# A change to a kernel

A Trainium2 kernel in Tile for eight cores. Each change is traced through the code before it is run; then its result is given, and at the end why.

## The inputs

From the reference program:

~~~python
kernel_name = 'mk_prb_d1_jaxref_r8_66ae17'
_drawn_inputs = setup_float32
def setup_float32(seed: int=0):
    np.random.seed(seed)
    _w = jnp.asarray
    def _L0_attn_setup():
        import jax, jax.numpy as jnp
        import numpy as np
        HIDDEN = 256
        HEADS = 16
        HEAD_DIM = HIDDEN // HEADS
        NEG = -10000000000.0
        key = jax.random.key(0)
        k1, k2, k3 = jax.random.split(key, 3)
        x = jax.random.normal(k1, (2, 256, HIDDEN), dtype=jnp.float32)
        w_qkv = jax.random.normal(k2, (HIDDEN, 3 * HIDDEN), dtype=jnp.float32) / np.sqrt(HIDDEN)
        w_out = jax.random.normal(k3, (HIDDEN, HIDDEN), dtype=jnp.float32) / np.sqrt(HIDDEN)
        return {'x': x, 'w_qkv': w_qkv, 'w_out': w_out}
    _L0_attn_in = _L0_attn_setup()
    def _L0_ffn_setup():
        import jax, jax.numpy as jnp
        import numpy as np
        BF16 = jnp.bfloat16
        E4M3 = jnp.float8_e4m3fn
        FEATURES = 256
        HIDDEN = 1024
        B, S = (4, 256)
        def _qdot(x, w, out_dtype=BF16):
            return jnp.dot(x.astype(E4M3), w.astype(E4M3), preferred_element_type=out_dtype)
        key = jax.random.key(0)
        k1, k2, k3 = jax.random.split(key, 3)
        x = jax.random.normal(k1, (B, S, FEATURES), dtype=BF16)
        w_gating = jax.random.normal(k2, (2, FEATURES, HIDDEN), dtype=jnp.float32) / np.sqrt(FEATURES)
        w_linear = jax.random.normal(k3, (HIDDEN, FEATURES), dtype=jnp.float32) / np.sqrt(HIDDEN)
        return {'x': x, 'w_gating': w_gating, 'w_linear': w_linear}
    _L0_ffn_in = _L0_ffn_setup()
    _d = {'L0_attn_x': _L0_attn_in['x'], 'L0_attn_w_qkv': _L0_attn_in['w_qkv'], 'L0_attn_w_out': _L0_attn_in['w_out'], 'L0_ffn_w_gating': _L0_ffn_in['w_gating'], 'L0_ffn_w_linear': _L0_ffn_in['w_linear']}
    _x0 = _d['L0_attn_x']
    _d['L0_attn_x'] = jax.random.normal(jax.random.fold_in(jax.random.key(0), 1), (16, 256, 256), dtype=_x0.dtype)
    del _x0
    return _d
def setup_float32(seed=0):
    import zlib
    import numpy as np
    out = dict(_drawn_inputs(seed))
    spreads = {}
    factors = {}
    for name, (base, spread) in spreads.items():
        noise = np.random.default_rng([zlib.crc32(name.encode()), seed]).standard_normal(out[name].shape)
        drawn = base * np.exp(spread * noise) if base else spread * noise
        out[name] = jnp.asarray(drawn.astype(out[name].dtype))
    for name, factor in factors.items():
        out[name] = (out[name] * factor).astype(out[name].dtype)
    return out
def setup_inputs():
    return {k: jnp.asarray(v).astype(jnp.bfloat16) for k, v in setup_float32(0).items()}
~~~

## The kernel

This version passes the check below.

~~~python
import contextlib
import math
from concourse import mybir
from concourse.libnrt import (
    PhysicalAddress,
    get_dma_mask_from_physical,
    logical_to_physical_core_id,
)
from concourse.masks import make_identity
ACT = mybir.ActivationFunctionType
ALU = mybir.AluOpType
ENG = mybir.EngineType
BF = mybir.dt.bfloat16
F16 = mybir.dt.float16
F32 = mybir.dt.float32
I16 = mybir.dt.int16
I32 = mybir.dt.int32
GRID = 1.5 * 2.0**30
DOWN, UP = 2.0**-8, 2.0**8
ALL8 = ("core_a", "core_b", "hbm")
def input_shard_spec():
    return {
        "L0_attn_x": (ALL8, None, None),
        "L0_ffn_w_gating": (None, None, ALL8),
        "L0_ffn_w_linear": (ALL8, None),
    }
def kernel(tc, ins, outs):
    nc = tc.nc
    x, w_qkv, w_out = ins["L0_attn_x"], ins["L0_attn_w_qkv"], ins["L0_attn_w_out"]
    w_gat, w_lin = ins["L0_ffn_w_gating"], ins["L0_ffn_w_linear"]
    out = outs[0]
    groups = [list(range(8))]
    def grid(o, i):
        nc.vector.tensor_scalar(out=o, in0=i, scalar1=GRID, scalar2=GRID, op0=ALU.add, op1=ALU.subtract)
    def scale(eng, o, i, s):
        eng.tensor_scalar(out=o, in0=i, scalar1=s, scalar2=None, op0=ALU.mult)
    with contextlib.ExitStack() as es:
        sb = es.enter_context(tc.sbuf_pool(name="sb", bufs=1))
        wk = es.enter_context(tc.sbuf_pool(name="wk", bufs=2))
        ps = es.enter_context(tc.psum_pool(name="ps", bufs=8))
        xs = [sb.tile([128, 2, 256], BF, name=f"xs{b}") for b in range(2)]
        xr = x.rearrange("b (q p) f -> p b q f", p=128)
        nc.sync.dma_start(out=xs[0][:], in_=xr[:, 0])
        nc.scalar.dma_start(out=xs[1][:], in_=xr[:, 1])
        wsh = sb.tile([128, 6, 128], BF, name="wsh")
        wgr = w_gat.rearrange("g (k p) n -> p g k n", p=128)
        wq = sb.tile([128, 2, 768], BF, name="wq")
        nc.sync.dma_start(out=wq[:], in_=w_qkv.rearrange("(k p) n -> p k n", p=128))
        nc.scalar.dma_start(out=wsh[:, 0:2, :], in_=wgr[:, 1])
        nc.sync.dma_start(out=wsh[:, 2:4, :], in_=wgr[:, 0])
        nc.sync.dma_start(out=wsh[:, 4:6, :], in_=w_lin.rearrange("p (a n) -> p a n", a=2))
        wo = sb.tile([128, 2, 256], BF, name="wo")
        nc.sync.dma_start(out=wo[:], in_=w_out.rearrange("(k p) n -> p k n", p=128))
        es.enter_context(tc.manual_schedule(engines={ENG.PE, ENG.DVE, ENG.Activation, ENG.Pool}))
        nc.scalar.preload_act_table_set("natural_log_exp_and_others")
        epst = sb.tile([128, 1], F32, name="epst")
        nc.vector.memset(epst[:], 1e-5)
        lnd = sb.tile([128, 1], F32, name="lnd")
        nc.vector.memset(lnd[:], math.log(DOWN))
        warm = sb.tile([128, 512], BF, name="warm")
        nc.vector.memset(warm[:], 0.0)
        pidx = sb.tile([128, 1], I32, name="pidx")
        nc.gpsimd.iota(pidx[:], pattern=[[0, 1]], base=0, channel_multiplier=1)
        podd = sb.tile([128, 1], I32, name="podd")
        nc.vector.tensor_scalar(out=podd[:], in0=pidx[:], scalar1=4, scalar2=1,
                                op0=ALU.logical_shift_right, op1=ALU.bitwise_and)
        ident16 = sb.tile([128, 128], F16, name="ident16")
        make_identity(nc, ident16[:])
        mh = [sb.tile([128, 1], F32, name=f"mh{i}") for i in range(2)]
        nc.vector.tensor_copy(out=mh[1][:], in_=podd[:])
        nc.vector.tensor_scalar(out=mh[0][:], in0=mh[1][:], scalar1=-1.0, scalar2=1.0, op0=ALU.mult, op1=ALU.add)
        va = [sb.tile([128, 2, 16, 18], BF, name=f"va{b}") for b in range(2)]
        for b in range(2):
            nc.gpsimd.memset(va[b][:, :, :, 16:18], DOWN)
        ident = sb.tile([128, 128], BF, name="ident")
        nc.gpsimd.tensor_copy(out=ident[:], in_=ident16[:])
        w1 = sb.tile([128, 8, 2, 128], F16, name="w1")
        w2 = sb.tile([128, 8, 4, 128], F16, name="w2")
        land = [sb.tile([128, 8, 256], BF, name=f"land{t}") for t in range(4)]
        res = [sb.tile([128, 256], BF, name=f"res{t}") for t in range(4)]
        cc = es.enter_context(
            tc.collective(replica_groups=groups, shared_outs=[w1[:], w2[:]] + [e[:] for e in land], sems=6)
        )
        def heat(n, w=512):
            pw = ps.tile([128, 512], F32, name="pw", tag="s")
            for _ in range(n):
                nc.tensor.matmul(out=pw[:, 0:w], lhsT=warm[:, 0:128], rhs=warm[:, 0:w], start=True, stop=True)
        xh = [sb.tile([128, 2, 256], F16, name=f"xh{b}") for b in range(2)]
        xnT = [sb.tile([128, 2, 256], F16, name=f"xnT{b}") for b in range(2)]
        xq = [sb.tile([128, 2, 256], F16, name=f"xq{b}") for b in range(2)]
        qT = {(i, b, j): sb.tile([128, 256], BF, name=f"qT{i}{b}{j}") for i in range(2) for b in range(2) for j in range(2)}
        kT = {(b, j): sb.tile([128, 256], BF, name=f"kT{b}{j}") for b in range(2) for j in range(2)}
        mvs = {}
        pts = {}
        def stats(b):
            st = wk.tile([128, 2, 6], F32, name="st")
            mv = wk.tile([128, 2, 2], F32, name="mv")
            rs = wk.tile([128, 2], F32, name="rs")
            for q in range(2):
                nc.vector.bn_stats(out=st[:, q, :], in_=xs[b][:, q, :])
            mvs[b] = (st, mv, rs)
        def moments(b):
            st, mv, rs = mvs[b]
            for q in range(2):
                nc.vector.bn_aggr(out=mv[:, q, :], in_=st[:, q, :])
            nc.scalar.activation(out=rs[:], in_=mv[:, :, 1], func=ACT.Ln, bias=epst[:], scale=1.0)
            nc.scalar.activation(out=rs[:], in_=rs[:], func=ACT.Exp, scale=-0.5, bias=lnd[:])
        def norm(b):
            _, mv, rs = mvs[b]
            for q in range(2):
                nc.vector.tensor_scalar(out=xh[b][:, q, :], in0=xs[b][:, q, :], scalar1=mv[:, q, 0:1],
                                        scalar2=rs[:, q : q + 1], op0=ALU.subtract, op1=ALU.mult)
        def flip(b):
            pts[b] = ps.tile([128, 2, 256], F16, name="pt", tag="s")
            for q in range(2):
                for k in range(2):
                    nc.tensor.transpose(out=pts[b][:, k, q * 128 : (q + 1) * 128],
                                        in_=xh[b][:, q, k * 128 : (k + 1) * 128], identity=ident16[:])
        def qk(b, j):
            pqk = ps.tile([128, 2, 256], F32, name="pqk", tag="s")
            for i, c in enumerate((256, 0)):
                for k in range(2):
                    nc.tensor.matmul(out=pqk[:, i, :], lhsT=wq[:, k, c + 128 * j : c + 128 * j + 128],
                                     rhs=xnT[b][:, k, :], start=(k == 0), stop=(k == 1))
            return pqk
        def qmask(eng, i, b, j, pqk):
            if eng is nc.scalar:
                eng.activation(out=qT[i, b, j][:], in_=pqk[:, 1, :], func=ACT.Copy, scale=mh[i][:])
            else:
                eng.tensor_scalar(out=qT[i, b, j][:], in0=pqk[:, 1, :], scalar1=mh[i][:], scalar2=None, op0=ALU.mult)
        def kcopy(b, j, pqk):
            nc.vector.tensor_copy(out=kT[b, j][:], in_=pqk[:, 0, :])
        def vproj(b):
            pv = ps.tile([128, 2, 256], F32, name="pv", tag="s")
            for u in range(2):
                for k in range(2):
                    nc.tensor.matmul(out=pv[:, u, :], lhsT=xnT[b][:, k, u * 128 : (u + 1) * 128],
                                     rhs=wq[:, k, 512:768], start=(k == 0), stop=(k == 1))
            return pv
        def vcopy(b, pv):
            nc.vector.tensor_copy(out=va[b][:, :, :, 0:16], in_=pv[:].rearrange("p u (h d) -> p u h d", h=16))
        ff1 = [sb.tile([128, 4, 512], BF, name=f"ff1{h}") for h in range(2)]
        attn = [sb.tile([128, 4, 4, 16], BF, name=f"attn{qd}") for qd in range(4)]
        lsum = sb.tile([128, 4, 16], F32, name="lsum")
        Pt = {}
        mask = dict(compare_op=ALU.is_ge, fill=0.0, base=0, channel_multiplier=-1)
        def scores(qd, u):
            P = Pt[qd, u] = wk.tile([128, 2, 512], BF, name=f"P{u}", bufs=4)
            s = [ps.tile([128, 512], F32, name="s", tag="s") for _ in range(2)]
            parts = [(u, h) for h in range(2)] if u < 2 else [(b, h) for b in range(2) for h in range(2)]
            w = 256 if u < 2 else 128
            k0 = 256 - w
            for n, (b, h) in enumerate(parts):
                for i in range(2):
                    p = 2 * qd + i
                    rr = slice(32 * (p % 4), 32 * (p % 4) + 32)
                    nc.tensor.matmul(out=s[i][:, n * w : (n + 1) * w], lhsT=kT[b, p // 4][rr, k0 : k0 + 128],
                                     rhs=qT[h, b, p // 4][rr, k0:256], start=True, stop=True)
            for i in range(2):
                nc.scalar.activation(out=P[:, i, :], in_=s[i][:], func=ACT.Exp, scale=0.25 * UP * UP)
            n = 2 if u < 2 else 4
            d = P[:].rearrange("p i (n q) -> p (i n) q", n=n)[:, :, 0:128]
            nc.gpsimd.affine_select(out=d, in_=d, pattern=[[0, 2 * n], [1, 128]], **mask)
        def weighted(qd):
            P = [Pt.pop((qd, u)) for u in range(3)]
            O = ps.tile([128, 4, 4, 17], F32, name="O", tag="s")
            for b in range(2):
                for i in range(2):
                    for h in range(2):
                        g, hh = 2 * i + h, 4 * qd + 2 * i + h
                        nc.tensor.matmul(out=O[:, 2 * b, g, :], lhsT=P[b][:, i, h * 256 : h * 256 + 128],
                                         rhs=va[b][:, 0, hh, 0:17], start=True, stop=True)
                        nc.tensor.matmul(out=O[:, 2 * b + 1, g, :], lhsT=P[b][:, i, h * 256 + 128 : h * 256 + 256],
                                         rhs=va[b][:, 0, hh, 0:17], start=True, stop=False)
                        c = (2 * b + h) * 128
                        nc.tensor.matmul(out=O[:, 2 * b + 1, g, :], lhsT=P[2][:, i, c : c + 128],
                                         rhs=va[b][:, 1, hh, 0:17], start=False, stop=True)
            rl = lsum[:, :, 4 * qd : 4 * qd + 4]
            nc.vector.reciprocal(out=rl, in_=O[:, :, :, 16])
            nc.vector.tensor_tensor(out=attn[qd][:], in0=O[:, :, :, 0:16],
                                    in1=rl.unsqueeze(3).broadcast_to([128, 4, 4, 16]), op=ALU.mult)
        def up(m):
            pf = ps.tile([128, 512], F32, name="pf", tag="s")
            for b in range(2):
                for k in range(2):
                    nc.tensor.matmul(out=pf[:, b * 256 : (b + 1) * 256], lhsT=w1[:, m, k, :], rhs=xq[b][:, k, :],
                                     start=(k == 0), stop=(k == 1))
            scale(nc.vector, ff1[m // 4][:, m % 4, :], pf[:], UP)
        wh = [sb.tile([128, n, 128], F16, name=f"wh{i}") for i, n in enumerate((2, 4))]
        def share(i, lo, hi, w):
            grid(wh[i][:].bitcast(I16), wh[i][:].bitcast(I16))
            cc.remote_dma_broadcast_einops(w[:], wh[i][:], remote_sem=cc.sems[i], repeat="R p a n -> S p R a n")
        wos = sb.tile([128, 2, 256], BF, name="wos")
        heat(8)
        stats(0)
        moments(0)
        stats(1)
        moments(1)
        norm(0)
        flip(0)
        heat(2)
        norm(1)
        nc.scalar.activation(out=wh[0][:], in_=wsh[:, 0:2, :], func=ACT.Copy, scale=DOWN)
        nc.scalar.activation(out=wh[1][:], in_=wsh[:, 2:6, :], func=ACT.Copy, scale=DOWN)
        nc.vector.tensor_copy(out=xnT[0][:], in_=pts[0][:])
        share(0, 0, 2, w1)
        flip(1)
        p00 = qk(0, 0)
        nc.vector.tensor_copy(out=xnT[1][:], in_=pts[1][:])
        share(1, 2, 6, w2)
        cc.wait_inc(cc.sems[0], 16, acquire=[w1[:]])
        cc.wait_inc(cc.sems[1], 16, acquire=[w2[:]])
        p10 = qk(1, 0)
        kcopy(0, 0, p00)
        qmask(nc.scalar, 0, 0, 0, p00)
        qmask(nc.scalar, 1, 0, 0, p00)
        pv0 = vproj(0)
        kcopy(1, 0, p10)
        qmask(nc.vector, 0, 1, 0, p10)
        qmask(nc.vector, 1, 1, 0, p10)
        vcopy(0, pv0)
        scores(0, 0)
        scores(1, 0)
        pv1 = vproj(1)
        scores(0, 1)
        p01 = qk(0, 1)
        scores(0, 2)
        for b in range(2):
            grid(xq[b][:].bitcast(I16), xnT[b][:].bitcast(I16))
        kcopy(0, 1, p01)
        qmask(nc.vector, 0, 0, 1, p01)
        qmask(nc.vector, 1, 0, 1, p01)
        vcopy(1, pv1)
        p11 = qk(1, 1)
        scores(1, 1)
        kcopy(1, 1, p11)
        qmask(nc.vector, 0, 1, 1, p11)
        qmask(nc.vector, 1, 1, 1, p11)
        up(0)
        scores(1, 2)
        up(1)
        scores(2, 0)
        weighted(0)
        up(2)
        scores(2, 1)
        up(3)
        weighted(1)
        scores(2, 2)
        scale(nc.vector, wos[:], wo[:], DOWN * DOWN)
        up(4)
        scores(3, 2)
        up(5)
        scores(3, 0)
        up(6)
        weighted(2)
        scores(3, 1)
        up(7)
        act = [[sb.tile([128, 4, 128], F16, name=f"act{t}{h}") for h in range(2)] for t in range(4)]
        gl = {}
        def gate(t, h):
            pf = ps.tile([128, 4, 128], F32, name="pg", tag="s")
            for i in range(4):
                for k in range(2):
                    nc.tensor.matmul(out=pf[:, i, :], lhsT=w2[:, 4 * h + i, k, :],
                                     rhs=xq[t // 2][:, k, (t % 2) * 128 : (t % 2) * 128 + 128],
                                     start=(k == 0), stop=(k == 1))
            g = gl[t, h] = wk.tile([128, 4, 128], BF, name="g", bufs=8)
            nc.scalar.activation(out=g[:], in_=pf[:], func=ACT.Gelu_apprx_tanh, scale=UP * UP)
        def glu(t):
            for h in range(2):
                nc.vector.tensor_tensor(out=act[t][h][:], in0=gl[t, h][:], in1=ff1[h][:, :, t * 128 : (t + 1) * 128],
                                        op=ALU.mult)
            for h in range(2):
                grid(act[t][h][:].bitcast(I16), act[t][h][:].bitcast(I16))
        attnT = [sb.tile([128, 512], BF, name=f"attnT{k}") for k in range(2)]
        def turn(k):
            pt = ps.tile([128, 512], BF, name="pt2", tag="s")
            for t in range(4):
                for i in range(2):
                    nc.tensor.transpose(out=pt[64 * i : 64 * i + 64, t * 128 : (t + 1) * 128],
                                        in_=attn[2 * k + i][:, t].rearrange("p h d -> p (h d)"), identity=ident[:])
            nc.vector.tensor_copy(out=attnT[k][:], in_=pt[:])
        py = {}
        def outproj(t):
            py[t] = ps.tile([128, 256], F32, name="py", tag="s")
            for k in range(2):
                nc.tensor.matmul(out=py[t][:], lhsT=attnT[k][:, t * 128 : (t + 1) * 128], rhs=wos[:, k, :],
                                 start=(k == 0), stop=False)
        def down(t):
            for m in range(8):
                nc.tensor.matmul(out=py[t][:], lhsT=act[t][m // 4][:, m % 4, :],
                                 rhs=w2[:, m, 2:4, :].rearrange("p a n -> p (a n)"), start=False, stop=(m == 7))
        def finish(t):
            nc.vector.scalar_tensor_tensor(out=res[t][:], in0=py[t][:], scalar=UP * UP, in1=xs[t // 2][:, t % 2, :],
                                           op0=ALU.mult, op1=ALU.add)
        gate(0, 0)
        gate(0, 1)
        gate(1, 0)
        gate(1, 1)
        weighted(3)
        glu(0)
        gate(2, 0)
        gate(2, 1)
        turn(0)
        turn(1)
        glu(1)
        gate(3, 0)
        gate(3, 1)
        outproj(0)
        down(0)
        outproj(1)
        down(1)
        glu(2)
        finish(0)
        outproj(2)
        down(2)
        glu(3)
        outproj(3)
        down(3)
        for t in range(1, 4):
            finish(t)
        outr = out.rearrange("(r b) (q p) f -> p r (b q) f", r=8, p=128)
        for arm in tc.SwitchCoreId([ENG.Pool, ENG.SP]):
            rank = arm.logical % 8
            root = logical_to_physical_core_id(arm.logical - rank, arm.node_id_4)
            if rank:
                pa = PhysicalAddress.from_phys(root, node_id=arm.node_id_4)
                dm = get_dma_mask_from_physical(arm.pa.phys, root)
                for t in range(4):
                    cc.remote_dma(land[t][:, rank, :], res[t][:], remote_sem=cc.sems[2 + t],
                                  pid=pa.pnc, routing_id=pa.rid, dma_engine_mask=dm)
            else:
                cc.wait_entry_barrier(synchronizes=[land[0][:]])
                n = 0
                for r in range(1, 8):
                    src = logical_to_physical_core_id(arm.logical + r, arm.node_id_4)
                    n += get_dma_mask_from_physical(src, root).bit_count()
                for t in range(4):
                    nc.sync.dma_start(out=outr[:, 0, t, :], in_=res[t][:])
                    cc.wait_inc(cc.sems[2 + t], n, acquire=[land[t][:]])
                    nc.sync.dma_start(out=outr[:, 1:8, t, :], in_=land[t][:, 1:8, :])
~~~

## The check

Each version is built for the chip and then run in the instruction-level simulator with its race detector on. The run must end, and the outputs must be finite and agree with the reference within bounds. A version can fail by a data race, a semaphore race, a deadlock, NaN or inf, wrong values, a read of memory that it has not written, or a refusal by the build. The simulator fills memory that was never written with NaN and refuses most reads of bytes that still belong to an earlier tile. Tile gives a tile its slot at its first write; tiles of one tag take their slots in the order in which the code first writes them, while other ready work may be reordered; a deadlock over slots is found when the kernel is built.

## Change 1, to the kernel above

~~~diff
--- before.py
+++ after.py
@@ -299,8 +299,24 @@
         gate(1, 1)
         weighted(3)
         glu(0)
+        ones = sb.tile([128, 1], BF, name="ones")
+        nc.vector.memset(ones[:], 1.0)
+        okm = sb.tile([128, 64], BF, name="okm")
+        nc.vector.tensor_scalar(out=okm[:], in0=lsum[:].rearrange("p a b -> p (a b)"), scalar1=1e-30, scalar2=None, op0=ALU.is_ge)
+        nc.vector.scalar_tensor_tensor(out=okm[:], in0=lsum[:].rearrange("p a b -> p (a b)"), scalar=1e30, in1=okm[:], op0=ALU.is_le, op1=ALU.mult)
         gate(2, 0)
+        pc = ps.tile([1, 64], F32, name="pc", tag="s")
+        nc.tensor.matmul(out=pc[:], lhsT=ones[:], rhs=okm[:], start=True, stop=True)
+        flag = sb.tile([1, 1], I32, name="flag")
+        nc.vector.tensor_reduce(out=flag[:], in_=pc[:], axis=mybir.AxisListType.X, op=ALU.add)
         gate(2, 1)
+        rv = nc.values_load(flag[0:1, 0:1], engines=(ENG.Pool, ENG.Activation, ENG.PE, ENG.DVE), min_val=0, max_val=8192)
+        with tc.If(rv < 8192):
+            px = ps.tile([128, 512], F32, name="px", tag="s")
+            nc.tensor.matmul(out=px[:], lhsT=warm[:, 0:128], rhs=warm[:], start=True, stop=True)
+            nc.scalar.activation(out=warm[:], in_=px[:], func=ACT.Exp, scale=0.25)
+            nc.gpsimd.affine_select(out=warm[:, 0:128], in_=warm[:, 0:128], pattern=[[1, 128]], **mask)
+            nc.vector.tensor_copy(out=attn[0][:].rearrange("p a b c -> p (a b c)"), in_=warm[:, 0:256])
         turn(0)
         turn(1)
         glu(1)
~~~

### Trace

1. Hunks in diff order, all inserted after `glu(0)`.
 - `ones`: SBUF [128,1] BF, memset on DVE.
 - `okm`: SBUF [128,64] BF, two DVE instructions reading `lsum`, the second also reading `okm`.
 - `pc`: PSUM [1,64] F32, a new tile of tag `s` between the `pg` tiles of `gate(2, 0)` and `gate(2, 1)`; one matmul.
 - `flag`: SBUF [1,1] I32, DVE reduce out of `pc`.
 - `rv`: register on Pool, Activation, PE and DVE, loaded from `flag`.
 - `tc.If(rv < 8192)`: `px` (tag `s`), then writes to `warm` and `attn[0]` on PE, ACT, Pool and DVE.
 No named semaphore, DMA or collective call is altered.

2. Is every byte of `lsum` written before `okm` reads it? `lsum` is [128,4,16]. `weighted(qd)` does `rl = lsum[:, :, 4 * qd : 4 * qd + 4]` and `nc.vector.reciprocal(out=rl, ...)`. qd = 0 fills heads 0..3, qd = 1 fills 4..7, qd = 2 fills 8..11. qd = 3 fills 12..15, and that call, `weighted(3)`, stands before `glu(0)`, hence before the new lines on DVE. All 64 columns on 128 partitions are therefore written. The read follows a write on the same engine; the Trainium skill's Vector page warns that the drain alone does not make that safe and a semaphore is needed, and Tile tracks this dependence and emits the wait.

3. What value do the comparisons see? `O[..., 16]` is the sum of P times the column set by `nc.gpsimd.memset(va[b][:, :, :, 16:18], DOWN)`, so it is (sum of exponentials)/256, and `lsum` is 256 over that sum. A causal row has 1 to 256 exponentials including the diagonal one. Scores of this size cannot send the reciprocal under 1e-30 or over 1e30. Thus the first instruction gives 1.0 everywhere. The second gives (1.0) * 1.0 = 1.0 in place: `out` and `in1` are the same [128,64] unit-step pattern, so each element is read before its own replacement. Both inputs are in SBUF and start at partition 0, so the two-quadrant hazard does not arise.

4. Does the count reach the constant exactly? The matmul has K = 128, M = 1, N = 64: `lhsT=ones[:]` is [128,1], `rhs=okm[:]` is [128,64], both BF, output [1,64] F32 = 256 bytes in one bank, with `start=True, stop=True`. Each column gives 128. The reduce sums 64 columns: 64 * 128 = 8192, exact in fp32 and in int32. `rv < 8192` is false, and `max_val=8192` admits the value.

5. Is the reduce legal? It is on DVE, reads one PSUM operand on partition 0 along the free axis, and writes a 4-byte integer to SBUF. A builder check on low-precision accumulation could matter: the output is I32, not a 2-byte float, and no printed line shows that check's dtype rule. The Trainium skill does not say either that such an output is refused; integer outputs are converted from the fp32 datapath. This remains a residual doubt and not a traced fault.

6. Other operands of the hunk. `attn[0][:].rearrange("p a b c -> p (a b c)")` is 4*4*16 = 256 columns, matching `warm[:, 0:256]`. `px` is [128,512] F32 = 2 KiB, one bank. The matmul reads `warm` 128 and 512 columns. `affine_select` is on Pool with SBUF on both sides, pattern [[1,128]] against 128 columns, and `**mask` supplies the remaining arguments. The PSUM read of `px` is by ACT, which may read PSUM. New SBUF is 2 + 128 + 4 bytes before padding, small.

7. Could the slots of tag `s` lock? There are 8. The order of first writes around the change is: `up(7)` pf, four `pg`, `O` of `weighted(3)`, `pg(2,0)`, `pc`, `pg(2,1)`, `px`, two `pt2`, `pg(3,0)`, `pg(3,1)`, py0, py1, py2, py3. Take `pc`: the 8 most recent tiles, itself included, are pf(7), pg00, pg01, pg10, pg11, O, pg20, pc; it needs the slot of something older, the last score tile, released by ACT's Exp, which is ahead of every `pg` activation. `pg(2,1)` needs pf(7)'s slot, released by DVE's `scale` inside `up(7)`. `px` needs pg00's slot, released by the first Gelu. The two `pt2` take those of pg01 and pg10. `pg(3,0)` and `pg(3,1)` take those of pg11 and O; O is released by the DVE multiply before `glu(0)`. py0 takes pg20's, py1 pc's, py2 pg21's, py3 px's. pc is released by the reduce, which no later PE work gates. Every releaser lies earlier in its queue than anything that waits on the new tile.

8. Is there a cycle across queues? PE: gate(2,0) matmuls, `pc` matmul (waits DVE's second `okm`), gate(2,1), load of `rv`. DVE: `weighted(3)`, `glu(0)`, memset, two `okm`, reduce (waits the `pc` matmul), load. `glu(0)` needs only `gl[0, *]` from ACT's first two Gelus. ACT: Gelus through (2,1), then load, which waits the reduce. Pool: old selects, then load. The chain goes PE, DVE, PE, DVE, then all four, always forward.

9. Do the four register loads meet a written `flag`? The only writer of `flag` is the reduce; the load names `flag[0:1, 0:1]`, the same 4 bytes. How `values_load` orders its read is an unseen builder line; Tile tracks accesses to its tiles, so the semaphore comes from the same mechanism as for any reader.

10. Which engines meet the branch? The body uses PE, ACT, Pool and DVE, exactly the four in `engines=`. SP has no instruction inside; its later DMAs sit in the `SwitchCoreId` arms. Is SP required to hold `rv`? No printed line asks it; `tc.SwitchCoreId([ENG.Pool, ENG.SP])` likewise names a subset of engines.

11. What if the arm is skipped and a later wait counts on an increment in it? `turn(0)` reads `attn[0]`, written in the arm by `tensor_copy`, and py3 follows `px`. Tile schedules an `If` as one discrete unit and generates its semaphores, so the untaken path is part of its own accounting. Nothing hand-counted is in the arm: `cc.sems` waits of 16 are earlier and the `n` waits later.

12. Activation tables: Exp in the arm and Gelu in `gate(3, *)` after it belong to different sets. The Trainium skill's activation-table page says loads are placed per block by the back end, so the join need not inherit a table from the arm. On the untaken path Gelu follows Gelu.

13. Does the skipped body leave outputs alone? `attn[0]` keeps the normal data, `warm` has no later reader, and `turn`, `outproj`, `down` and `finish` are unchanged. The values are those of the earlier version.

14. Weighing: no certain fault was traced. The riskiest new access is the load of `flag` on four engines behind `nc.vector.tensor_reduce(out=flag[:], in_=pc[:], ...)`, closed by that single writer of the same tile. The doubts left are a builder refusal, over the I32 reduce or the `If` under `manual_schedule`, and less so a lock at the branch. The forecast is a pass, with refusal as the main alternative.

Verdict before the run: it passes the check (chance of passing: 64 in 100).

### Result

The version was refused by the build.

~~~text
ValueError: Not accumulating in float32! This might be a precision bug. Fix or silence `with nc.allow_low_precision(reason=...):`
~~~

## Trying a fix

The message says that an accumulation does not go to float32. The change adds one accumulating Vector instruction, `nc.vector.tensor_reduce(out=flag[:], in_=pc[:], axis=mybir.AxisListType.X, op=ALU.add)`, and its output comes from `flag = sb.tile([1, 1], I32, name="flag")`. Step 5 of the trace raised this possibility but left it as a doubt. The input `pc` is F32 and the sum 64 * 128 = 8192 is exact, but the builder refuses the output type, whatever the values are. A repair that keeps this add-reduce and leaves the check on has to supply an F32 destination for the add, and still an I32 word for `values_load`. A separate F32 tile followed by a converting copy supplies both, and the check stays on. The other accumulations printed are matmuls into F32 PSUM tiles, so no second place needs the cure.

~~~diff
--- before.py
+++ after.py
@@ -309,5 +309,7 @@
         nc.tensor.matmul(out=pc[:], lhsT=ones[:], rhs=okm[:], start=True, stop=True)
         flag = sb.tile([1, 1], I32, name="flag")
-        nc.vector.tensor_reduce(out=flag[:], in_=pc[:], axis=mybir.AxisListType.X, op=ALU.add)
+        flagf = sb.tile([1, 1], F32, name="flagf")
+        nc.vector.tensor_reduce(out=flagf[:], in_=pc[:], axis=mybir.AxisListType.X, op=ALU.add)
+        nc.vector.tensor_copy(out=flag[:], in_=flagf[:])
         gate(2, 1)
         rv = nc.values_load(flag[0:1, 0:1], engines=(ENG.Pool, ENG.Activation, ENG.PE, ENG.DVE), min_val=0, max_val=8192)
~~~

The add now ends in F32, which is what the message asks for, and the copy converts an exact 8192 to I32, so `rv < 8192` stays false. The new tile adds 4 bytes per partition before padding, and the copy follows the reduce on DVE with a tracked dependence. The main risk is a fault that the refusal hid: the four-engine load, or the `If` under `manual_schedule`, whose rules are not printed. A pass is more likely than not. Chance of passing: 72 in 100.

The patched version passed the check.

The run confirms that the F32 destination satisfies the build and that no second fault appears in this check; the patched version was not run on a chip. The patch cures the fault for the check and leaves the check on. It gives up no part of the change, and adds one DVE copy before the load. "The other accumulations printed are matmuls" is too narrow: `bn_stats` and `bn_aggr` also gather sums, into the F32 tiles `st` and `mv`.

## Why change 1 failed

The rule comes from the refusal itself: an add-reduce has to write float32 unless the check is explicitly silenced, and a 4-byte integer output does not count as float32. Before the change the kernel printed no `tensor_reduce`, its statistics went to F32 tiles and its matmuls accumulated into F32 PSUM, so the rule had nothing to object to.

On a chip. The build refuses this version, so no program exists and nothing reaches a chip.

On a chip. The build refuses this version, so no program exists and nothing reaches a chip.

The trace in hindsight. Step 5 stood at the right line and left it open: "no printed line shows that check's dtype rule", then "a residual doubt and not a traced fault". It set the I32 output apart from "a 2-byte float" and went no further. The stated check names only a refusal by the build and not this rule, but step 5 itself raised "low-precision accumulation", and the hunk prints `op=ALU.add` beside an I32 `out`; the kernel above prints no reduce into an integer tile to lean on. That pairing should have weighed more in the forecast, since a build refusal precedes every run. Step 14 named a refusal over the I32 reduce as a doubt, yet weighed it below a pass, and that forecast was wrong. It also called the load of `flag` the riskiest new access, while the refused line was the reduce that it quotes beside it.

Step 7 holds on the slot of `pc`: the seven first writes before it are pg20, O, pg11, pg10, pg01, pg00 and pf(7), so the eighth back is a score tile of `scores(3, 1)`, released by ACT's Exp. Steps 3 and 4 hold as well. Steps 9 to 12 concern parts that the patched version keeps, except that the one writer of `flag` in step 9 is now the copy, and that version passed.

To carry over. When a change adds a `tensor_reduce` with `op=ALU.add`, check the dtype of its output tile: the builder refuses an I32 output as not accumulating in float32, even where the sum is exact, unless the reduce goes to an F32 tile first or the check is explicitly silenced.
